# A change to a kernel

A Trainium2 kernel in raw Bass. Each change is traced through the code before it is run; then its result is given, and at the end why.

## The inputs

From the reference program:

~~~python
kernel_name = 'mk_adaln_d1_jaxref_r4_2ade34'
~~~

The reference program's inputs, by name, type and shape:

~~~text
L0_attn_x: float32 [2, 2048, 256]
L0_attn_qkv_w: float32 [768, 256]
L0_attn_out_w: float32 [256, 256]
L0_attn_hex_w: float32 [6, 256]
L0_attn_hamming_lambda_logit: float32 []
L0_attn_q6_w: float32 [6, 256]
L0_attn_transforms: float32 [7, 6, 6]
L0_attn_transform_weights: float32 [16, 7]
L0_attn_scale_logit: float32 []
L0_attn_sips_alpha: float32 [1]
L0_attn_sips_beta: float32 [1]
L0_ffn_rw1: float32 [256, 1024]
L0_ffn_rb1: float32 [1024]
L0_ffn_rw2: float32 [1024, 8]
L0_ffn_rb2: float32 [8]
L0_ffn_w1: float32 [8, 256, 1024]
L0_ffn_b1: float32 [8, 1024]
L0_ffn_w2: float32 [8, 1024, 256]
L0_ffn_b2: float32 [8, 256]
L0_c: float32 [2, 256]
L0_wmod: float32 [256, 1536]
~~~

## The kernel

This version passes the check below. Parts that the changes do not touch are left out, as marked.

~~~python
from contextlib import ExitStack
import concourse.bass as bass
from concourse import mybir
ACT = mybir.ActivationFunctionType
ALU = mybir.AluOpType
F32 = mybir.dt.float32
F32R = mybir.dt.float32r
U32 = mybir.dt.uint32
AX_X = mybir.AxisListType.X
ds = bass.ds
P = 128
B, T, D, H, HD, NT, HEX = 2, 2048, 256, 16, 16, 7, 6
NTOK = B * T
HID, E, TOPK = 1024, 8, 2
KC = D // P
BLK = 512
TPB = BLK // P
NBLK = T // BLK
NTILE = NTOK // P
HG = 4
NG = H // HG
NIT = B * NG
ROWS = 64
HROWS = 2 * HEX
BIAS_ROWS = 4 * HROWS + 2
VW = 32
SAFE = 60.0
EPS = 1e-5
NET = -(-(NTOK * TOPK // P + E) // 2) * 2
ROWS_E = NET * P
REGION = NTOK + P
VOID = E * REGION
PAY = D + 4
DIFF_PROB, SECOND_PROB, FIRST_EXPERT, TOKEN = range(D, PAY)
LW = 32
N_RBLK = B * NBLK
def diagonal_steps(qb):
    k = TPB * qb
    late = lambda j, column: (k + j, column, j * P, BLK - j * P)
    return [(qb, [late(0, 0)]), (qb, [late(3, 0), late(1, P)]), (qb, [late(2, 2 * P)])]
assert TPB == 4
STEPS = [step for qb in range(NBLK) for step in
         [(qb, [(kt, 0, 0, BLK)]) for kt in range(TPB * qb)] + diagonal_steps(qb)]
NSTEP = len(STEPS)
LAST_OF = {qb: max(s for s, (q, _) in enumerate(STEPS) if q == qb) for qb in range(NBLK)}
FIRST_OF = {qb: min(s for s, (q, _) in enumerate(STEPS) if q == qb) for qb in range(NBLK)}
LAST_USE = {c: max(s for s, (_, pieces) in enumerate(STEPS) if any(piece[0] // TPB == c for piece in pieces))
            for c in range(NBLK)}
DIAG = [s for s, (qb, pieces) in enumerate(STEPS) if pieces[0][0] >= TPB * qb]
PE_LEAD = 3
DVE_LEAD = 2
NBUF = 4
assert NSTEP % NBUF == 0
def first_column(step):
    return min(column for _, column, _, _ in STEPS[step][1])
def build(nc, a, out):
    dram = {}
    def scratch(name, shape, dt=F32):
        dram[name] = nc.dram_tensor(name, shape, dt, kind="Internal").ap()
    scratch("q_split", (B * H * 2 * HD, T))
    scratch("k_split", (B * H * 2 * HD, T))
    scratch("lat_split", (B * H * 4 * HEX, T))
    scratch("soft_split", (B * 4 * HEX, T))
    scratch("code_split", (B * 2 * 4 * HEX, T))
    scratch("guard_split", (B * H * 2, T))
    scratch("v_rows", (B * T, H * VW))
    scratch("o_t", (NIT * P, T))
    scratch("x_rows", (VOID + P, PAY))
    with ExitStack() as ctx:
        modrow = ctx.enter_context(nc.sbuf_tensor("modrow", [P, B * 6 * D], F32))
        ident = ctx.enter_context(nc.sbuf_tensor("ident", [P, P], F32))
        scal = ctx.enter_context(nc.sbuf_tensor("scal", [P, 16], F32))
        with ExitStack() as c2:
            x_sb = c2.enter_context(nc.sbuf_tensor("x_sb", [P, NTILE * D], F32))
            stats = c2.enter_context(nc.sbuf_tensor("stats", [P, NTILE * 2], F32))
            rstd = c2.enter_context(nc.sbuf_tensor("rstd", [P, NTILE], F32))
            lattice = c2.enter_context(nc.sbuf_tensor("lattice", [HEX, H * HEX], F32))
            stage_modulation(nc, a, modrow, ident, scal, x_sb, stats, rstd, lattice)
            stage_projection(nc, a, dram, modrow, ident, scal, x_sb, lattice)
        rows_sb = ctx.enter_context(nc.sbuf_tensor("rows_sb", [P, NTILE * PAY], F32))
        x_back = ctx.enter_context(nc.semaphore("x_back"))
        stage_attention(nc, a, dram, scal, rows_sb, x_back)
        sb = lambda scope, n, shape, dt=F32: scope.enter_context(nc.sbuf_tensor(n, shape, dt))
        tile_expert = sb(ctx, "tile_expert", [P, NET], U32)
        expert_f = sb(ctx, "expert_f", [P, NET])
        tile_row = sb(ctx, "tile_row", [P, NET], U32)
        token_f = sb(ctx, "token_f", [P, NTILE + 1])
        all_ones = sb(ctx, "all_ones", [P, P])
        pad_base = sb(ctx, "pad_base", [P, E])
        tile_first = sb(ctx, "tile_first", [P, NET])
        blank = sb(ctx, "blank", [P, PAY])
        pad_row = sb(ctx, "pad_row", [P, E], U32)
        w1_in = ctx.enter_context(nc.semaphore("w1_in"))
        w1 = sb(ctx, "w1", [P, E * KC * HID])
        with ExitStack() as c2:
            rw1 = sb(c2, "rw1", [P, KC * HID])
            rw1_hi = sb(c2, "rw1_hi", [P, KC * HID], F32R)
            rw1_lo = sb(c2, "rw1_lo", [P, KC * HID], F32R)
            rw2 = sb(c2, "rw2", [P, HID // P, LW])
            rb1 = sb(c2, "rb1", [P, HID // P])
            rb2 = sb(c2, "rb2", [P, E])
            before = sb(c2, "before", [P, P])
            expert_iota = sb(c2, "expert_iota", [P, E])
            region_base = sb(c2, "region_base", [P, E])
            router_weights = (rw1_hi, rw1_lo, rw2, rb1, rb2, before, all_ones, expert_iota, region_base)
            stats2 = sb(c2, "stats2", [P, NTILE * 2])
            rstd2 = sb(c2, "rstd2", [P, NTILE])
            stage_output(nc, a, dram, modrow, ident, rows_sb, stats2, rstd2, token_f, blank, out,
                         rw1, router_weights, pad_base, tile_first, x_back)
            stage_router(nc, a, dram, modrow, ident, rows_sb, stats2, rstd2, token_f, blank, w1, w1_in, out,
                         router_weights, pad_base, tile_first, tile_expert, expert_f, tile_row, pad_row)
        stage_experts(nc, a, dram, modrow, ident, tile_expert, expert_f, tile_row, w1, w1_in,
                      out)
HAM, SCALE, ALPHA, BETA, SIG_HAM, SIG_SCALE, HALF_LAM, LAT_SCALE, INV_BETA, ROOM = range(10)
def stage_modulation(nc, a, modrow, ident, scal, x_sb, stats, rstd, lattice):
    with ExitStack() as ctx:
        sb = lambda n, s, dt=F32: ctx.enter_context(nc.sbuf_tensor(n, s, dt))
        sem = lambda n: ctx.enter_context(nc.semaphore(n))
        wmod = sb("wmod", [P, KC, 6 * D])
        c_t = sb("c_t", [P, KC, B])
        c_silu = sb("c_silu", [P, KC, B])
        c_wide = sb("c_wide", [P, KC, B, P])
        bn = sb("bn", [P, NTILE, 6])
        shift = sb("shift", [P, NTILE])
        gate = sb("gate", [P, D])
        gate_abs = sb("gate_abs", [P, D])
        gate_sign = sb("gate_sign", [P, D])
        trans = sb("trans", [HEX, NT, HEX])
        tw = sb("tw", [HEX, H, NT])
        tw_max = sb("tw_max", [HEX, H])
        tw_sum = sb("tw_sum", [HEX, H])
        lat_term = sb("lat_term", [HEX, H, HEX])
        mod_ps = ctx.enter_context(nc.psum_tensor("mod_ps", [P, B * 6 * D], F32))
        XQ = 4
        c_in, w_in, small_in = sem("c_in"), sem("w_in"), sem("small_in")
        x_in = [sem(f"x_in{q}") for q in range(XQ)]
        shift_ready = sem("shift_ready")
        silu_done, wide_done, mod_done = sem("silu_done"), sem("wide_done"), sem("mod_done")
        var_ready, std_ready, exp_in_ready, exp_ready = (
            sem("var_ready"), sem("std_ready"), sem("exp_in_ready"), sem("exp_ready"))
        chain = sem("mod_chain")
        block = ctx.enter_context(nc.Block())
        def load_x(sp, q):
            n = NTILE // XQ
            sp.dma_start(x_sb[:, q * n * D:(q + 1) * n * D].rearrange("p (n d) -> p n d", d=D),
                         a["x"].rearrange("(n p) d -> p n d", p=P)[:, q * n:(q + 1) * n, :]).then_inc(x_in[q], 16)
        @block.sync
        def _(sp):
            sp.dma_start(c_t[:, :, :], a["c_t"].rearrange("(k p) b -> p k b", p=P)).then_inc(c_in, 16)
            sp.dma_start(ident[:, :], a["ident"]).then_inc(small_in, 16)
            sp.dma_start(scal[:, 0:4], a["scalars"].partition_broadcast(P)).then_inc(small_in, 16)
            sp.dma_start(trans[:, :, :], a["transforms"]).then_inc(small_in, 16)
            sp.dma_start(tw[:, :, :].rearrange("p h t -> p (h t)"),
                         a["transform_weights"].partition_broadcast(HEX)).then_inc(small_in, 16)
            load_x(sp, 0)
            sp.dma_start(wmod[:, :, :], a["wmod"].rearrange("(k p) n -> p k n", p=P)).then_inc(w_in, 16)
            for q in range(1, XQ):
                load_x(sp, q)
        @block.scalar
        def _(act):
            act.wait_ge(c_in, 16)
            act.activation(c_silu[:, :, :], c_t[:, :, :], ACT.Silu).then_inc(silu_done, 1)
            act.wait_ge(small_in, 64)
            act.activation(scal[:, SIG_HAM:SIG_SCALE + 1], scal[:, HAM:SCALE + 1], ACT.Exp,
                           scale=-1.0).then_inc(exp_ready, 1)
            act.wait_ge(exp_in_ready, 1)
            act.activation(tw[:, :, :], tw[:, :, :], ACT.Exp, scale=2.0).then_inc(exp_ready, 1)
            act.wait_ge(var_ready, 1)
            act.activation(rstd[:, :], rstd[:, :], ACT.Sqrt).then_inc(std_ready, 1)
            act.wait_ge(shift_ready, 1)
            for n in range(NTILE):
                tile = x_sb[:, n * D:(n + 1) * D]
                act.activation(tile, tile, ACT.Identity, bias=shift[:, n:n + 1], scale=rstd[:, n:n + 1])
        @block.tensor
        def _(pe):
            pe.wait_ge(w_in, 16)
            pe.wait_ge(wide_done, 1)
            for b in range(B):
                for n in range(3):
                    col = b * 6 * D + n * BLK
                    for k in range(KC):
                        mm = pe.matmul(mod_ps[:, col:col + BLK], c_wide[:, k, b, :],
                                       wmod[:, k, n * BLK:(n + 1) * BLK], start=(k == 0), stop=(k == KC - 1))
            mm.then_inc(mod_done, 1)
        @block.vector
        def _(dve):
            done = [0]
            def then_wait(ins):
                done[0] += 1
                ins.then_inc(chain, 1)
                dve.wait_ge(chain, done[0])
            dve.wait_ge(silu_done, 1)
            dve.tensor_copy(c_wide[:, :, :, :],
# ... lines 194 to 240 left out
            for b in range(B):
                for part in range(6):
                    cols = slice((b * 6 + part) * D, (b * 6 + part + 1) * D)
                    if part % 3 == 0:
                        dve.tensor_copy(modrow[:, cols], mod_ps[:, cols])
                    elif part % 3 == 1:
                        dve.tensor_scalar(modrow[:, cols], mod_ps[:, cols], 1.0, None, ALU.add)
                    else:
                        then_wait(dve.tensor_copy(gate[:, :], mod_ps[:, cols]))
# ... lines 250 to 252 left out
                        then_wait(dve.tensor_scalar(gate_sign[:, :], mod_ps[:, cols], 0.0, 2.0,
                                                    ALU.is_ge, ALU.mult))
                        then_wait(dve.scalar_tensor_tensor(modrow[:, cols], gate_sign[:, :], -1.0,
                                                           gate_abs[:, :], ALU.add, ALU.mult))
def stage_projection(nc, a, dram, modrow, ident, scal, x_sb, lattice):
    with ExitStack() as ctx:
        sb = lambda n, s, dt=F32: ctx.enter_context(nc.sbuf_tensor(n, s, dt))
        ps = lambda n, s: ctx.enter_context(nc.psum_tensor(n, s, F32))
        sem = lambda n: ctx.enter_context(nc.semaphore(n))
# ... lines 262 to 301 left out
        N_QK, N_W, N_S, N_L, N_G, N_V = 2, 4, 4, 4, 2, 1
        ST_0, TRANS_0, LO_0, LAT_0, V_0, GUARD_0, GMM_0, SABS_0, H_0 = 16, TPB, 4, 1, 1, 2, 1, 1, 1
        def part_rows(name, sides, parts, n, side, part, b, c):
            view = dram[name].rearrange("(z h q r) t -> z h q r t", h=sides, q=parts, r=n)
            return view[ds(b, 1), side, part, :, ds(c * BLK, BLK)].rearrange("z h r t -> (z h) r t")
        @block.sync
        def _(sp):
# ... lines 309 to 314 left out
            with sp.Fori(0, B) as b, sp.Fori(0, NBLK) as c:
# ... lines 316 to 336 left out
                sp.wait_ge(v_ready, i + (V_0 + 1))
                sp.dma_start(dram["v_rows"][ds(i * BLK, BLK), :].rearrange("(n p) v -> p n v", p=P),
                             v_st[:, :, :, :].rearrange("p t h v -> p t (h v)")).then_inc(st_v, 16)
                sp.wait_ge(g_ready, i + 1)
# ... lines 341 to 347 left out
        def _(pool):
            pool.sem_inc(h_ready, H_0)
            with pool.Fori(0, B) as b, pool.Fori(0, NBLK) as c:
                for t in range(TPB):
                    tile = b * (NBLK * TPB) + c * TPB + t
                    pool.wait_ge(h_ready, tile + H_0)
                    pool.sem_inc(waited, 1)
                    pool.tensor_tensor(xm[:, :], x_sb[:, ds(tile * D, D)], modrow[:, ds(b * (6 * D) + D, D)],
                                       ALU.mult).then_inc(norm_step, 1)
                    pool.wait_ge(norm_step, tile + 1)
                    pool.wait_ge(transposed, tile + (TRANS_0 - TPB + 1))
                    pool.sem_inc(waited, 1)
                    pool.tensor_tensor(h[:, t, :], xm[:, :], modrow[:, ds(b * (6 * D), D)],
                                       ALU.add).then_inc(h_ready, 1)
        @block.tensor
        def _(pe):
# ... lines 364 to 366 left out
            with pe.Fori(0, B * NBLK) as i:
                pe.wait_ge(v_ready, i + V_0)
                for t in range(TPB):
                    pe.wait_ge(h_ready, i * TPB + (t + 1 + H_0))
                    for k in range(KC):
                        tr = pe.transpose(tv_ps[:, k * BLK + t * P:k * BLK + (t + 1) * P],
                                          h[:, t, k * P:(k + 1) * P], ident[:, :])
                    tr.then_inc(transposed, 1)
                pe.wait_ge(h_t_ready, i + 1)
# ... lines 376 to 466 left out
def stage_attention(nc, a, dram, scal, rows_sb, x_back):
    with ExitStack() as ctx:
        sb = lambda n, s, dt=F32: ctx.enter_context(nc.sbuf_tensor(n, s, dt))
        ps = lambda n, s: ctx.enter_context(nc.psum_tensor(n, s, F32))
        sem = lambda n: ctx.enter_context(nc.semaphore(n))
# ... lines 472 to 475 left out
        v_sb = sb("v_sb", [P, T // P, HG * VW])
        probs = sb("probs", [P, NBUF, HG, BLK])
        o_sb = sb("o_sb", [P, 2, BLK])
        raw_ps = ps("raw_ps", [P, HG, BLK])
# ... lines 480 to 490 left out
        N_LOADS = 6 + 4 + 3 + 1 + 1
        PV_0, TANH_0, SUM_0, O_0, ST_0 = NSTEP, 1, 2, 1, 16
        def load_block(sp, it, c):
            cols = slice(c * BLK, (c + 1) * BLK)
            load = lambda dst, src: sp.dma_start(dst.bitcast(F32), src).then_inc(loaded[c], 16)
            heads = lambda name, n: dram[name][ds(it * (HG * n), HG * n), cols]
            k_rows = heads("k_split", 2 * HD).rearrange("(j z s r) t -> z s r j t", z=2, s=2, r=HD)
            q_rows = heads("q_split", 2 * HD).rearrange("(j z r) t -> z r j t", z=2, r=2 * HD)
# ... lines 499 to 509 left out
            load(u_mv[0:n, :, cols], heads("lat_split", n).rearrange("(j r) t -> r j t", r=n))
            soft = dram["soft_split"][ds(it // NG * n, n), cols]
            load(u_mv[n:2 * n, :, cols], soft.rearrange("r (o t) -> r o t", o=1).broadcast_to([n, HG, BLK]))
            load(u_mv[2 * n:BIAS_ROWS, :, cols], heads("guard_split", 2).rearrange("(j r) t -> r j t", r=2))
            load(w_st[0:2 * n, cols], dram["code_split"][ds(it // NG * (2 * n), 2 * n), cols])
            sp.dma_start(v_sb[:, c * TPB:(c + 1) * TPB, :],
                         dram["v_rows"][ds(it // NG * T + c * BLK, BLK), ds(it % NG * (HG * VW), HG * VW)
                                        ].rearrange("(n p) v -> p n v", p=P)
                         ).then_inc(loaded[c], 16)
        def store_out(sp, it, qb):
            sp.wait_ge(o_ready, it * NBLK + (O_0 + qb + 1))
            sp.dma_start(dram["o_t"][ds(it * P, P), qb * BLK:(qb + 1) * BLK],
                         o_sb[:, qb % 2, :]).then_inc(o_stored[qb % 2], 16)
        @block.sync
# ... lines 524 to 532 left out
            def iteration(it, last):
                for qb in range(NBLK):
                    if qb == NBLK - 1 and not last:
                        for c in range(NBLK):
                            load_block(sp, it + 1, c)
                    store_out(sp, it, qb)
# ... lines 539 to 544 left out
        def _(pool):
# ... lines 546 to 548 left out
            with pool.Fori(0, NIT) as it:
                for s in DIAG:
                    pool.wait_ge(exp_ready, it * NSTEP + (s + 1))
                    pool.sem_inc(waited, 1)
                    for _, column, _, _ in STEPS[s][1]:
                        tri = probs[:, s % NBUF, :, column:column + P]
                        mask = pool.affine_select(out=tri, in_=tri, compare_op=ALU.is_ge, fill=0.0, base=0,
                                                  pattern=[[0, HG], [1, P]], channel_multiplier=-1)
                    mask.then_inc(mask_ready, 1)
        @block.tensor
        def _(pe):
            pe.sem_inc(pv_mm, PV_0)
            def raw_scores(it, s):
                qb, pieces = STEPS[s]
                if s == FIRST_OF[qb]:
                    pe.wait_ge(loaded[qb], it * (16 * N_LOADS) + 16 * N_LOADS)
                pe.wait_ge(tanh_ready, it * NSTEP + (s + TANH_0))
                for kt, column, query, width in pieces:
                    for hd in range(HG):
                        mm = pe.matmul(raw_ps[:, hd, column:column + width],
                                       k_st[:, hd // 2, kt * P:(kt + 1) * P],
                                       q_mv[:, hd, qb * BLK + query:qb * BLK + query + width],
                                       start=True, stop=True)
                mm.then_inc(raw_mm, 1)
            def bilinear(it, s, heads):
                qb, pieces = STEPS[s]
                for hd in heads:
                    pe.wait_ge(sum_ready, it * (HG * NSTEP) + (HG * s + hd - 1 + SUM_0))
                    for kt, column, query, width in pieces:
                        mm = pe.matmul(bil_ps[:, hd % 2, column:column + width], w_st[:, kt * P:(kt + 1) * P],
                                       u_mv[:, hd, qb * BLK + query:qb * BLK + query + width],
                                       start=True, stop=True)
                    mm.then_inc(bil_mm, 1)
            def weighted_values(it, s):
# ... lines 583 to 589 left out
                for kt, column, query, width in pieces:
                    for hd in range(HG):
                        mm = pe.matmul(o_ps[hd * VW:(hd + 1) * VW, query:query + width],
                                       v_sb[:, kt, hd * VW:(hd + 1) * VW],
                                       probs[:, s % NBUF, hd, column:column + width],
                                       start=(s == FIRST_OF[qb]), stop=(s == LAST_OF[qb]))
                mm.then_inc(pv_mm, 1)
            FIRST_TWO, LAST_TWO = (0, 1), (2, 3)
            for s in range(PE_LEAD):
                raw_scores(0, s)
                if s:
                    bilinear(0, s - 1, LAST_TWO)
                bilinear(0, s, FIRST_TWO)
            def iteration(it, last):
                for s in range(NSTEP):
                    at = lambda n: (it, n) if n < NSTEP else None if last else (it + 1, n - NSTEP)
                    if at(s + PE_LEAD):
                        raw_scores(*at(s + PE_LEAD))
                    if at(s + PE_LEAD - 1):
                        bilinear(*at(s + PE_LEAD - 1), LAST_TWO)
                    weighted_values(it, s)
                    if at(s + PE_LEAD):
                        bilinear(*at(s + PE_LEAD), FIRST_TWO)
            with pe.Fori(0, NIT - 1) as it:
                iteration(it, False)
            iteration(NIT - 1, True)
        @block.scalar
        def _(act):
            act.sem_inc(tanh_ready, TANH_0)
            def tanh(it, s):
                first = first_column(s)
                act.wait_ge(raw_mm, it * NSTEP + (s + 1))
                act.wait_ge(pv_mm, it * NSTEP + (PV_0 + s + 1 - NBUF))
                act.activation(probs[:, s % NBUF, :, first:BLK], raw_ps[:, :, first:BLK], ACT.Tanh
                               ).then_inc(tanh_ready, 1)
            def exp(it, s):
                first = first_column(s)
                act.wait_ge(sum_ready, it * (HG * NSTEP) + (HG * (s + 1) + SUM_0))
                scores = probs[:, s % NBUF, :, first:BLK]
                act.activation(scores, scores, ACT.Exp).then_inc(exp_ready, 1)
            tanh(0, 0)
            def iteration(it, last):
                for s in range(NSTEP):
                    if s + 1 < NSTEP:
                        tanh(it, s + 1)
                    elif not last:
                        tanh(it + 1, 0)
                    exp(it, s)
# ... lines 638 to 641 left out
        def _(dve):
# ... lines 643 to 646 left out
            def score_sums(it, s):
                first = first_column(s)
                dve.wait_ge(tanh_ready, it * NSTEP + (s + 1 + TANH_0))
                for hd in range(HG):
                    dve.wait_ge(bil_mm, it * (HG * NSTEP) + (HG * s + hd + 1))
                    scores = probs[:, s % NBUF, hd, first:BLK]
                    dve.scalar_tensor_tensor(scores, scores, scal[:, ALPHA:ALPHA + 1],
                                             bil_ps[:, hd % 2, first:BLK], ALU.mult, ALU.add
                                             ).then_inc(sum_ready, 1)
            def evacuate(it, qb):
                dve.wait_ge(pv_mm, it * NSTEP + (PV_0 + LAST_OF[qb] + 1))
                dve.wait_ge(o_stored[qb % 2], it * (16 * NBLK // 2) + (16 * (qb // 2) + ST_0))
                dve.tensor_copy(o_sb[:, qb % 2, :], o_ps[:, :]).then_inc(o_ready, 1)
            for s in range(DVE_LEAD):
                score_sums(0, s)
            def iteration(it, last):
                for s in range(NSTEP):
                    ahead = s + DVE_LEAD
                    if ahead < NSTEP:
                        score_sums(it, ahead)
                    elif not last:
                        score_sums(it + 1, ahead - NSTEP)
                    if s == LAST_OF[STEPS[s][0]]:
                        evacuate(it, STEPS[s][0])
# ... lines 671 to 673 left out
def skewed(eng, total, lag, unroll, emit):
    peeled = -(-lag // unroll) * unroll
    for m in range(peeled):
        emit(m, m, lambda k: 0 <= m - k < total)
    with eng.Fori(peeled // unroll, total // unroll) as i:
        for u in range(unroll):
            emit(i * unroll + u, u, lambda k: True)
    for m in range(total, total + lag):
        emit(m, m, lambda k: 0 <= m - k < total)
def stage_output(nc, a, dram, modrow, ident, rows_sb, stats2, rstd2, token_f, blank, out, rw1, router_weights,
                 pad_base, tile_first, x_back):
    with ExitStack() as ctx:
        sb = lambda n, s, dt=F32: ctx.enter_context(nc.sbuf_tensor(n, s, dt))
        ps = lambda n, s: ctx.enter_context(nc.psum_tensor(n, s, F32))
        sem = lambda n: ctx.enter_context(nc.semaphore(n))
        OB = 4
# ... lines 690 to 701 left out
        rw1_hi, rw1_lo, rw2, rb1, rb2, before, all_ones, expert_iota, region_base = router_weights
# ... lines 703 to 711 left out
        def _(sp):
            ov = dram["o_t"].rearrange("(z g p) t -> z p g t", g=NG, p=P)
            def load(m, u, active):
                if active(0):
                    sp.wait_ge(o_tr_mm, m + (OTR_0 - OB + 1))
                    sp.sem_inc(waited, 1)
                    src = ov[ds(m // (NBLK * TPB), 1), :, :, ds(m % (NBLK * TPB) * P, P)]
                    sp.dma_start(o_t[:, u % OB, :, :], src.rearrange("z p g t -> (z p) g t")
                                 ).then_inc(o_in[u % OB], 16)
# ... lines 721 to 740 left out
            sp.wait_ge(blank_ready, 2)
            sp.dma_start(dram["x_rows"][VOID:VOID + P, :], blank[:, :]).then_inc(blank_stored, 16)
            sp.dma_start(out[NTOK:NTOK + P, :], blank[:, 0:D]).then_inc(blank_stored, 16)
            sp.wait_ge(blank_stored, 32)
        @block.tensor
        def _(pe):
# ... lines 747 to 750 left out
            def step(m, u, active):
                if active(0):
                    pe.wait_ge(o_in[u % OB], (m // OB) * 16 + 16)
                    pe.wait_ge(attn_ready, m + (ATTN_0 - 1))
                    for g in range(NG):
                        tr = pe.transpose(o_tr_ps[:, u % 2, g * P:(g + 1) * P], o_t[:, u % OB, g, :], ident[:, :])
                    tr.then_inc(o_tr_mm, 1)
                if active(1):
# ... lines 759 to 761 left out
                    for k in range(KC):
                        tr = pe.transpose(a_tr_ps[:, p, k * P:(k + 1) * P], attn[:, p, k * P:(k + 1) * P],
                                          ident[:, :])
                    tr.then_inc(a_tr_mm, 1)
                if active(2):
# ... lines 767 to 775 left out
        def _(act):
            act.sem_inc(attn_t_ready, ATT_0)
            with act.Fori(0, NTILE // 2) as i:
                for p in range(2):
                    n = i * 2 + p
                    act.wait_ge(a_tr_mm, n + (ATR_0 + 1))
                    act.wait_ge(proj_mm, n + (PROJ_0 - 1))
                    act.activation(attn_t[:, p, :], a_tr_ps[:, p, 0:D], ACT.Copy).then_inc(attn_t_ready, 1)
            act.wait_ge(var_ready, 1)
            act.activation(rstd2[:, :], rstd2[:, :], ACT.Sqrt).then_inc(std_ready, 1)
        @block.gpsimd
        def _(pool):
            pool.sem_inc(x1_ready, X1_0)
            pool.memset(rw2[:, :, :], 0.0).then_inc(rw2_zeroed, 1)
            pool.wait_ge(rw_in, 160)
            pool.tensor_copy(rw1_hi[:, :], rw1[:, :]).then_inc(rw1_split, 1)
            pool.wait_ge(rw1_split, 1)
            pool.tensor_tensor(rw1_lo[:, :], rw1[:, :], rw1_hi[:, :].bitcast(F32), ALU.subtract)
            pool.wait_ge(x_back, 16)
            with pool.Fori(0, NTILE) as n:
                pool.wait_ge(gated_ready, n + (GATED_0 + 1))
                x1 = rows_sb[:, ds(n * PAY, D)]
                pool.tensor_tensor(x1, x1, gated[:, :], ALU.add).then_inc(x1_ready, 1)
        @block.vector
        def _(dve):
# ... lines 801 to 807 left out
            def step(m, u, active):
# ... lines 809 to 818 left out
                if active(2):
                    n = m - 2
                    dve.wait_ge(proj_mm, n + (PROJ_0 + 1))
                    dve.wait_ge(x1_ready, n + X1_0)
                    gate = modrow[:, ds(n // (NBLK * TPB) * (6 * D) + 2 * D, D)]
                    dve.tensor_tensor(gated[:, :], proj_ps[:, u % 2, 0:D], gate, ALU.mult).then_inc(gated_ready, 1)
                if active(3):
# ... lines 826 to 840 left out
def stage_router(nc, a, dram, modrow, ident, rows_sb, stats2, rstd2, token_f, blank, w1, w1_in, out,
                 router_weights, pad_base, tile_first, tile_expert, expert_f, tile_row, pad_row):
    with ExitStack() as ctx:
        sb = lambda n, s, dt=F32: ctx.enter_context(nc.sbuf_tensor(n, s, dt))
        ps = lambda n, s: ctx.enter_context(nc.psum_tensor(n, s, F32))
        sem = lambda n: ctx.enter_context(nc.semaphore(n))
        HC = HID // P
        SLOTS = TPB * TOPK
        rw1_hi, rw1_lo, rw2, rb1, rb2, before, all_ones, expert_iota, region_base = router_weights
# ... lines 850 to 859 left out
        index8 = sb("index8", [P, TPB, E], U32)
        index_f = sb("index_f", [P, TPB, TOPK])
        hot = sb("r_hot", [P, TPB, TOPK, E])
        both = sb("r_both", [P, TPB, E])
        seen = sb("seen", [P, TPB + 1, E])
        row = sb("r_row", [P, TPB, E])
        picked = sb("r_picked", [P, TPB, TOPK, E])
        place_f = sb("place_f", [P, SLOTS])
        place = sb("place", [P, NTILE * TOPK], U32)
        HB = 3
        tr_ps = ps("tr_ps", [P, KC, BLK])
# ... lines 871 to 877 left out
        start = sb("start", [P, 2, E])
        passed = sb("passed", [P, NET, E])
        skipped = sb("skipped", [P, E])
        row_f = sb("row_f", [P, NET])
        waited = sem("r_waited")
        scattered, sums_mm, chain, pads_ready = (
# ... lines 884 to 894 left out
        N_RANK = TPB + 4
        N_ROW = 4
        bank_before = lambda hc: hc - HB if hc >= HB else max(
            h for h in range(HC) if h % HB == hc % HB) - HC
        def block_rows(m):
            return rows_sb[:, ds(m * (TPB * PAY), TPB * PAY)].rearrange("p (t d) -> p t d", d=PAY)
        @block.sync
        def _(sp):
            sp.dma_start(out[0:NTOK, :].rearrange("(n p) d -> p n d", p=P),
                         rows_sb[:, :].rearrange("p (n d) -> p n d", d=PAY)[:, :, 0:D]).then_inc(x1_stored, 16)
            w1v = w1[:, :].rearrange("p (e k n) -> p e k n", e=E, k=KC)
            for e in range(E):
                sp.dma_start(w1v[:, e], a["w1"][e].rearrange("(k p) n -> p k n", p=P)).then_inc(w1_in, 16)
        @block.tensor
        def _(pe):
            def step(m, u, active):
                if active(4):
                    pe.wait_ge(log_ready, m - 4 + (LOG_0 + 1))
                    pe.transpose(lgt_ps[:, 0:P], log_sb[:, :], ident[:, :]).then_inc(lgt_mm, 1)
                if active(5):
                    n = m - 5
# ... lines 916 to 930 left out
                if active(1):
# ... lines 932 to 934 left out
                    for t in range(TPB):
                        for k in range(KC):
                            tr = pe.transpose(tr_ps[:, k, t * P:(t + 1) * P],
                                              h2_blk[:, p, t, k * P:(k + 1) * P], ident[:, :])
                    tr.then_inc(tr_mm, 1)
                if active(2):
# ... lines 941 to 979 left out
        def _(pool):
            for n in range(N_RBLK):
                pool.wait_ge(h2_kept, n + 1 + H2K_0)
                pool.wait_ge(place_ready, n + 1 + PL_0)
                for t in range(TPB):
                    for s in range(TOPK):
                        tile = n * TPB + t
                        j = tile * TOPK + s
                        pool.indirect_dma_start(dram["x_rows"],
                                                bass.IndirectOffsetOnAxis(ap=place[:, j:j + 1], axis=0),
                                                rows_sb[:, tile * PAY:(tile + 1) * PAY], None).then_inc(scattered, 16)
            pool.wait_ge(pads_ready, 1)
            for e in range(E):
                pool.indirect_dma_start(dram["x_rows"], bass.IndirectOffsetOnAxis(ap=pad_row[:, e:e + 1], axis=0),
                                        blank[:, :], None).then_inc(scattered, 16)
            pool.wait_ge(scattered, 16 * (NTILE * TOPK + E))
        @block.vector
        def _(dve):
            def place_rows(n):
# ... lines 999 to 1002 left out
                dve.wait_ge(row_step, n * N_ROW + 1)
                for s in range(TOPK):
                    dve.tensor_tensor(picked[:, :, s, :], hot[:, :, s, :], row[:, :, :], ALU.mult
                                      ).then_inc(row_step, 1)
# ... lines 1007 to 1020 left out
            def choose(n):
# ... lines 1022 to 1034 left out
                dve.tensor_tensor(logit_diff[:, :], top8[:, :, 0], top8[:, :, 1], ALU.subtract
                                  ).then_inc(logit_diff_ready, 1)
                dve.tensor_copy(index_f[:, :, :], index8[:, :, 0:TOPK]).then_inc(rank_step, 1)
                dve.wait_ge(rank_step, n * N_RANK + 1)
                dve.tensor_tensor(hot[:, :, :, :].rearrange("p t s e -> p (t s) e"),
# ... lines 1040 to 1048 left out
                    dve.tensor_tensor(seen[:, t + 1, :], seen[:, t, :], both[:, t, :], ALU.add
                                      ).then_inc(rank_step, 1)
            def normalise(m, u):
                dve.wait_ge(tr_mm, m + (TR_0 - 1))
                dve.wait_ge(h2_kept, m + (H2K_0 - 1))
                for t in range(TPB):
                    tile = m * TPB + t
                    mod = m // NBLK * (6 * D)
                    dve.tensor_scalar(xn[:, 0, :], rows_sb[:, ds(tile * PAY, D)], rstd2[:, ds(tile, 1)],
                                      stats2[:, ds(tile * 2, 1)], ALU.mult, ALU.add).then_inc(ln_step, 1)
                    dve.wait_ge(ln_step, tile * 2 + 1)
                    dve.wait_ge(h2_ready, tile + H2_0)
                    dve.tensor_tensor(xn[:, 1, :], xn[:, 0, :], modrow[:, ds(mod + 4 * D, D)],
                                      ALU.mult).then_inc(ln_step, 1)
                    dve.wait_ge(ln_step, tile * 2 + 2)
                    dve.tensor_tensor(h2_blk[:, u % 2, t, :], xn[:, 1, :], modrow[:, ds(mod + 3 * D, D)],
                                      ALU.add).then_inc(h2_ready, 1)
            def step(m, u, active):
                if active(5):
                    place_rows(m - 5)
                if active(4):
                    choose(m - 4)
                if active(3):
                    n = m - 3
                    dve.wait_ge(log_mm, n + (LOGM_0 + 1))
                    dve.tensor_copy(log_sb[:, :], log_ps[:, 0:P]).then_inc(log_ready, 1)
                if active(1):
                    n, p = m - 1, (u - 1) % 2
                    dve.wait_ge(tr_mm, n + (TR_0 + 1))
                    dve.wait_ge(hid_mm, n * HC + (HIDM_0 - HC))
                    dve.tensor_copy(h2_hi[:, p, :, :], tr_ps[:, :, :]).then_inc(h2_t_step, 1)
                    dve.wait_ge(h2_t_step, n * 2 + (H2T_0 + 1))
                    dve.tensor_tensor(h2_lo[:, p, :, :], tr_ps[:, :, :], h2_hi[:, p, :, :].bitcast(F32),
                                      ALU.subtract).then_inc(h2_t_step, 1)
                if active(0):
                    normalise(m, u)
            dve.sem_inc(h2_ready, H2_0)
            dve.sem_inc(h2_t_step, H2T_0)
            dve.sem_inc(log_ready, LOG_0)
            dve.sem_inc(place_ready, PL_0)
            dve.memset(seen[:, :, :], 0.0).then_inc(seen_ready, 1)
            dve.tensor_copy(rows_sb[:, :].rearrange("p (n d) -> p n d", d=PAY)[:, :, TOKEN], token_f[:, 0:NTILE])
            dve.wait_ge(seen_ready, 1)
            skewed(dve, N_RBLK, 5, 2, step)
            done = [0]
            def then_wait(ins):
                done[0] += 1
                ins.then_inc(chain, 1)
                dve.wait_ge(chain, done[0])
            wide = lambda ap, shape: ap.broadcast_to(shape)
            dve.wait_ge(sums_mm, 1)
            dve.tensor_tensor(pad_row[:, :], rank_ps[:, TPB * E:TPB * E + E], pad_base[:, :], ALU.add
                              ).then_inc(pads_ready, 1)
            then_wait(dve.tensor_scalar(count[:, :], rank_ps[:, TPB * E:TPB * E + E], float(P - 1), None, ALU.add))
            then_wait(dve.tensor_copy(count_i[:, :], count[:, :]))
            then_wait(dve.tensor_scalar(count_i[:, :], count_i[:, :], 7, 7, ALU.logical_shift_right,
                                        ALU.logical_shift_left))
            then_wait(dve.tensor_copy(padded[:, :], count_i[:, :]))
            then_wait(dve.tensor_copy(start[:, 0, :], padded[:, :]))
            side = 0
            for d in (1, 2, 4):
                dve.tensor_copy(start[:, 1 - side, 0:d], start[:, side, 0:d])
                then_wait(dve.tensor_tensor(start[:, 1 - side, d:], start[:, side, d:],
                                            start[:, side, 0:E - d], ALU.add))
                side = 1 - side
            ends = start[:, side, :]
            then_wait(dve.tensor_scalar(tile_first[:, :], tile_first[:, :], float(P), None, ALU.mult))
            then_wait(dve.tensor_tensor(passed[:, :, :],
                                        wide(tile_first[:, :].rearrange("p (n o) -> p n o", o=1), [P, NET, E]),
                                        wide(ends.rearrange("p (o e) -> p o e", o=1), [P, NET, E]), ALU.is_ge))
            then_wait(dve.tensor_reduce(expert_f[:, :], passed[:, :, :], AX_X, ALU.add))
            then_wait(dve.tensor_scalar(expert_f[:, :], expert_f[:, :], float(E - 1), None, ALU.min))
            dve.tensor_copy(tile_expert[:, :], expert_f[:, :])
            then_wait(dve.tensor_scalar(skipped[:, :], padded[:, :], -1.0, float(REGION), ALU.mult, ALU.add))
            then_wait(dve.tensor_tensor(passed[:, :, :], passed[:, :, :],
                                        wide(skipped[:, :].rearrange("p (o e) -> p o e", o=1), [P, NET, E]),
                                        ALU.mult))
            then_wait(dve.tensor_reduce(row_f[:, :], passed[:, :, :], AX_X, ALU.add))
            then_wait(dve.tensor_tensor(row_f[:, :], row_f[:, :], tile_first[:, :], ALU.add))
            dve.tensor_scalar(tile_row[:, :], row_f[:, :], float(VOID), None, ALU.min)
def stage_experts(nc, a, dram, modrow, ident, tile_expert, expert_f, tile_row, w1, w1_in,
                  out):
    with ExitStack() as ctx:
        sb = lambda n, s, dt=F32: ctx.enter_context(nc.sbuf_tensor(n, s, dt))
        ps = lambda n, s: ctx.enter_context(nc.psum_tensor(n, s, F32))
        sem = lambda n: ctx.enter_context(nc.semaphore(n))
        HC = HID // P
        w2 = sb("w2", [P, E * HID // P * D])
        b1 = sb("b1", [P, E * HID // P])
        b2 = sb("b2", [P, E * D])
        rows = sb("rows", [P, 2, PAY])
        TR = 4
        late = sb("late", [P, TR])
        share = sb("share", [P, 2, TR])
        token = sb("token", [P, TR], U32)
        gate = sb("gate2", [P, D])
        rows_t = sb("rows_t", [P, 2, D])
        hid = sb("hid", [P, 2, HID])
        hid_t = sb("hid_t", [P, 2, HID])
        y = sb("y", [P, 2, D])
        x_tr_ps = ps("x_tr_ps", [P, BLK])
        fc1_ps = ps("fc1_ps", [P, HID])
        h_tr_ps = ps("h_tr_ps", [P, HID])
        fc2_ps = ps("fc2_ps", [P, BLK])
        rows_in = [sem(f"rows_in{p}") for p in range(2)]
        b1_in, w2_in = sem("b1_in"), sem("w2_in")
        added, y_free = sem("added"), sem("y_free")
        gate_diff_ready, gate_ready, y_sum_ready, share_step, meta_ready, waited = (
            sem("gate_diff_ready"), sem("gate_ready3"), sem("y_sum_ready"), sem("share_step"), sem("meta_ready"),
            sem("e_waited"))
        waited_dve = sem("e_waited_dve")
        x_tr_mm, rows_t_ready, fc1_mm, hid_ready, h_tr_mm, hid_t_ready, fc2_mm, y_ready = (
            sem("x_tr_mm"), sem("rows_t_ready"), sem("fc1_mm"), sem("hid_ready"), sem("h_tr_mm"),
            sem("hid_t_ready"), sem("fc2_mm"), sem("y_ready"))
        block = ctx.enter_context(nc.Block())
        XTR_0, RT_0, FC1_0, HID_0, HTR_0, HT_0, FC2_0, YS_0, Y_0, META_0, FREE_0 = 2, 1, 2, 1, 2, 1, 2, 1, TR, 2, TR
        @block.sync
        def _(sp):
            def step(m, u, active):
                if active(0):
                    sp.wait_ge(x_tr_mm, m + (XTR_0 - 1))
                    sp.wait_ge(meta_ready, m + (META_0 - 1))
                    row = sp.value_load(tile_row[0:1, ds(m, 1)], min_val=0, max_val=VOID)
                    sp.dma_start(rows[:, u % 2, :], dram["x_rows"][ds(row, P), :]).then_inc(rows_in[u % 2], 16)
            skewed(sp, NET, 0, 2, step)
        @block.gpsimd
        def _(pool):
            pool.sem_inc(y_free, FREE_0)
            with pool.Fori(0, NET // TR) as i:
                for u in range(TR):
                    n = i * TR + u
                    pool.wait_ge(y_ready, n + (Y_0 + 1))
                    pool.sem_inc(waited, 1)
                    pool.indirect_dma_start(out, bass.IndirectOffsetOnAxis(ap=token[:, u:u + 1], axis=0),
                                            y[:, u % 2, :], None, compute_op=ALU.add).then_inc(added, 16)
                    pool.wait_ge(added, n * 16 + 16)
                    pool.sem_inc(y_free, 1)
        @block.tensor
        def _(pe):
            pe.sem_inc(x_tr_mm, XTR_0)
            pe.sem_inc(fc1_mm, FC1_0)
            pe.sem_inc(h_tr_mm, HTR_0)
            pe.sem_inc(fc2_mm, FC2_0)
            pe.wait_ge(w1_in, 16 * E)
            def expert_of(n):
                return pe.value_load(tile_expert[0:1, ds(n, 1)], min_val=0, max_val=E - 1)
            def step(m, u, active):
                if active(0):
                    pe.wait_ge(rows_in[u % 2], (m // 2) * 16 + 16)
                    pe.wait_ge(rows_t_ready, m + RT_0)
                    for k in range(KC):
                        tr = pe.transpose(x_tr_ps[:, k * P:(k + 1) * P], rows[:, u % 2, k * P:(k + 1) * P],
                                          ident[:, :])
                    tr.then_inc(x_tr_mm, 1)
                if active(1):
                    n, p = m - 1, (u - 1) % 2
                    e = expert_of(n)
                    pe.wait_ge(rows_t_ready, n + (RT_0 + 1))
                    pe.wait_ge(hid_ready, n + HID_0)
                    for half in range(HID // BLK):
                        for k in range(KC):
                            mm = pe.matmul(fc1_ps[:, half * BLK:(half + 1) * BLK], rows_t[:, p, k * P:(k + 1) * P],
                                           w1[:, ds(e * (KC * HID) + (k * HID + half * BLK), BLK)],
                                           start=(k == 0), stop=(k == KC - 1))
                    mm.then_inc(fc1_mm, 1)
                if active(2):
                    n, p = m - 2, u % 2
                    pe.wait_ge(hid_ready, n + (HID_0 + 1))
                    pe.wait_ge(hid_t_ready, n + HT_0)
                    for hc in range(HC):
                        tr = pe.transpose(h_tr_ps[:, hc * P:(hc + 1) * P], hid[:, p, hc * P:(hc + 1) * P],
                                          ident[:, :])
                    tr.then_inc(h_tr_mm, 1)
                if active(3):
# ... lines 1223 to 1231 left out
                    mm.then_inc(fc2_mm, 1)
            skewed(pe, NET, 3, 2, step)
        @block.scalar
        def _(act):
# ... lines 1236 to 1242 left out
            def step(m, u, active):
                if active(2):
                    n, p = m - 2, u % 2
                    act.wait_ge(h_tr_mm, n + (HTR_0 + 1))
                    act.wait_ge(fc2_mm, n + (FC2_0 - 1))
                    e = act.value_load(tile_expert[0:1, ds(n, 1)], min_val=0, max_val=E - 1)
                    for hc in range(HC):
                        cols = slice(hc * P, (hc + 1) * P)
                        silu = act.activation(hid_t[:, p, cols], h_tr_ps[:, cols], ACT.Silu,
                                              bias=b1[:, ds(e * HC + hc, 1)])
                    silu.then_inc(hid_t_ready, 1)
            skewed(act, NET, 2, 2, step)
        @block.vector
        def _(dve):
# ... lines 1257 to 1260 left out
            dve.sem_inc(meta_ready, META_0)
            gates = [modrow[:, (6 * b + 5) * D:(6 * b + 6) * D] for b in range(B)]
            dve.tensor_tensor(gates[1], gates[1], gates[0], ALU.subtract).then_inc(gate_diff_ready, 1)
            dve.wait_ge(gate_diff_ready, 1)
            def expert_of(n):
                return dve.value_load(tile_expert[0:1, ds(n, 1)], min_val=0, max_val=E - 1)
            def step(m, u, active):
                if active(0):
# ... lines 1269 to 1276 left out
                if active(3):
                    n, p, k = m - 3, (u - 3) % 2, (u - 3) % TR
                    e = expert_of(n)
                    dve.wait_ge(y_ready, n + Y_0)
# ... lines 1281 to 1290 left out
                if active(0):
                    k = u % TR
                    col = lambda c: rows[:, u % 2, c:c + 1]
                    dve.wait_ge(rows_in[u % 2], (m // 2) * 16 + 16)
                    dve.wait_ge(y_ready, m + (Y_0 - TR + 1))
                    dve.wait_ge(y_free, m + (FREE_0 - TR + 1))
                    dve.sem_inc(waited_dve, 1)
                    dve.tensor_scalar(late[:, k:k + 1], col(TOKEN), float(T), None, ALU.is_ge)
                    dve.tensor_copy(token[:, k:k + 1], col(TOKEN))
                    dve.tensor_scalar(share[:, 0, k:k + 1], col(FIRST_EXPERT), expert_f[:, ds(m, 1)],
                                      col(DIFF_PROB), ALU.is_equal, ALU.mult).then_inc(share_step, 1)
                    dve.wait_ge(share_step, m + 1)
                    dve.tensor_tensor(share[:, 1, k:k + 1], share[:, 0, k:k + 1], col(SECOND_PROB), ALU.add
                                      ).then_inc(meta_ready, 1)
            skewed(dve, NET, 3, TR, step)
INPUTS = ["x", "c_t", "wmod", "ident", "scalars", "transforms", "transform_weights", "qkv_wt", "code_wt",
          "head_sum", "soft_sum", "out_wt", "rw1", "rw2", "rb1_cols", "rb2", "before", "ones", "iota",
          "region_base", "pad_base", "token_rows",
          "w1", "w2", "b1_cols", "b2"]
def kernel(**inputs):
    import numpy as np
# ... lines 1312 to 1317 left out
    given = {
        "x": flat(arr("attn_x").reshape(NTOK, D)),
        "c_t": flat(arr("c").T),
        "wmod": flat(arr("wmod")),
# ... lines 1322 to 1330 left out
        "rb2": flat(arr("ffn_rb2")),
        "w1": flat(arr("ffn_w1")),
        "w2": flat(arr("ffn_w2")),
        "b1_cols": flat(arr("ffn_b1").reshape(E * HID // P, P).T),
        "b2": flat(arr("ffn_b2").reshape(E * D)),
        "ident": np.eye(P, dtype=np.float32),
        "head_sum": np.repeat(np.eye(H, dtype=np.float32), HEX, axis=0),
        "soft_sum": np.repeat(np.array([[0.0], [1.0]], np.float32), HEX, axis=0).repeat(H, axis=1),
        "before": np.triu(np.ones((P, P), np.float32), 1),
        "ones": np.ones((P, P), np.float32),
        "iota": np.arange(NET, dtype=np.float32),
        "region_base": np.arange(E, dtype=np.float32) * REGION,
        "token_rows": (np.arange(P)[:, None] + np.arange(NTILE + 1)[None, :] * P).astype(np.float32),
# ... lines 1344 to 1347 left out
    a = {name: nc.dram_tensor(f"in_{name}", given[name].shape, F32, kind="ExternalInput").ap() for name in INPUTS}
    out = nc.dram_tensor("out", (NTOK + P, D), F32, kind="ExternalOutput").ap()
    build(nc, a, out)
    r = run_bass_kernel_spmd(nc, [arrays], core_ids=[0])
    return r.results[0]["out"][:NTOK].reshape(B, T, D)
~~~

## The check

Each version is built for the chip and then run in the instruction-level simulator with its race detector on. The run must end, and the outputs must be finite and agree with the reference within bounds. A version can fail by a data race, a semaphore race, a deadlock, NaN or inf, wrong values, a read of memory that it has not written, or a refusal by the build. The simulator fills memory that was never written with NaN and refuses most reads of bytes that still belong to an earlier tile. The race detector takes semaphore waits and drains, with what follows from them, as order. Queue order serves between TensorE's matmuls and transposes, except in the row-tile case below; on another engine it does not order a compute instruction's write after an earlier compute instruction's read, whatever the distance. It also counts as data races, when nothing orders them, two engines on one PSUM bank and 32-partition quadrant, reads included; two matmuls from different row tiles of one tiling mode into one bank and quadrant; and two Pool instructions in which different Q7 cores both read or both write the same 16 partitions, the cores being counted from each operand's start partition. A wait on an engine's compute instruction covers its earlier compute instructions. Most reads of SBUF or PSUM bytes last written under another tensor's name are refused, padding included.

## Change 1, to the kernel above

~~~diff
--- before.py
+++ after.py
@@ -47,9 +47,9 @@
 LAST_USE = {c: max(s for s, (_, pieces) in enumerate(STEPS) if any(piece[0] // TPB == c for piece in pieces))
             for c in range(NBLK)}
 DIAG = [s for s, (qb, pieces) in enumerate(STEPS) if pieces[0][0] >= TPB * qb]
-PE_LEAD = 3
+PE_LEAD = 4
 DVE_LEAD = 2
-NBUF = 4
+NBUF = 6
 assert NSTEP % NBUF == 0
 def first_column(step):
     return min(column for _, column, _, _ in STEPS[step][1])
~~~

### Trace

1. Diff, in order.
 - `PE_LEAD` goes from 3 to 4. It sets the prologue `for s in range(PE_LEAD)` and the steps `s + PE_LEAD`, `s + PE_LEAD - 1` on the tensor queue, touching `raw_ps`, `bil_ps`, `raw_mm`, `bil_mm`.
 - `NBUF` goes from 4 to 6. It sets the shape of `probs`, the slot `s % NBUF`, and the `pv_mm` wait in `tanh`.

2. The assert. `STEPS` holds 4·qb + 3 entries per block: 3, 7, 11, 15, so `NSTEP` = 36. 36 % 6 = 0, so `assert NSTEP % NBUF == 0` holds. `LAST_OF` = {0: 2, 1: 9, 2: 20, 3: 35}.

3. Space. `probs` grows from 4·4·512·4 = 32 KiB to 48 KiB per partition. Printed or inferable neighbours are `modrow` 12 KiB, `ident` 0.5, `rows_sb` 32.5, `v_sb` 8, `o_sb` 4. The declarations of `k_st`, `q_mv`, `w_st` and `u_mv` are left out. With their indexed widths as f32 (16, 32, 8, 32 KiB) the sum is about 193 KiB, under the roughly 208 KiB usable that the Trainium skill gives for SBUF. The exact total cannot be formed, yet nothing printed points to an overflow.

4. Slot reuse in `probs`. Does `tanh(s)` overwrite a slot still being read? It waits `pv_mm >= it * NSTEP + (PV_0 + s + 1 - NBUF)`. With PV_0 = 36 already added, s = 6 in iteration 0 requires 37, one completed `weighted_values`, which is step 0, the earlier user of slot 0. At s = 0 of iteration 1 it requires 36 + 36 - 5 = 67, meaning 31 completed, so step 30, also slot 0, is finished. The guard scales with `NBUF`; this closes.

5. `raw_ps` has one buffer. `raw_scores(s)` waits `tanh_ready` for s + 1, that is, s tanhs done, so `tanh(s-1)` has read the banks. The order holds for any lead; the remaining question is whether the wait can be met.

6. Prologue by hand. PE issues raw(0), bil(0, heads 0,1), raw(1), bil(0, 2,3), bil(1, 0,1), raw(2), bil(1, 2,3), bil(2, 0,1), raw(3), bil(2, 2,3), bil(3, 0,1). raw(3) needs tanh(2), which follows exp(0) on the scalar queue; exp(0) needs the four sums of step 0, which DVE does first. bil(2, head 2) needs `sum_ready` count 9, sum(2, head 0), issued by DVE in its trip s = 0 with no evacuation before it. bil(3, head 1) needs count 12, the end of step 2. All met.

7. PE trip s = 0: raw(4) needs tanh(3), after exp(1): met. bil(3, head 2) needs count 13, sum(3, 0), in DVE trip 1: met, as no evacuation stands at s = 0. `weighted_values(0)` follows exp and mask of step 0; its own waits are left out, but nothing rests on them. Trip s = 1: raw(5) needs tanh(4), after exp(2); bil(4, head 2) needs count 17, sum(4, 0), which DVE trip 2 issues before its evacuation: met. bil(5, heads 0,1) needs counts 19 and 20, also step 4: met.

8. PE trip s = 2. raw(6) needs tanh(5), behind exp(3): reachable, and tanh(5) needs `pv_mm >= 36`. Then bil(5, LAST_TWO) for head 2 waits `it * (HG * NSTEP) + (HG * s + hd - 1 + SUM_0)` = 20 + 2 - 1 + 2 = 23, a count of 21: sum(5, head 0). Who issues it? DVE trip s = 3, since `ahead = s + DVE_LEAD` and `DVE_LEAD` is still 2. Can DVE reach trip 3?

9. DVE trip 2 issues `score_sums(0, 4)` and then, because `s == LAST_OF[STEPS[s][0]]` (2 == LAST_OF[0]), `evacuate(0, 0)`. That waits `pv_mm >= 36 + 2 + 1 = 39`, requiring `weighted_values(0, 2)`. On PE that call sits after `bilinear(*at(s + PE_LEAD - 1), LAST_TWO)` in the same trip, the very call held in step 8. PE waits for sum(5, 0); DVE cannot issue it before the evacuation; the evacuation waits for PE.

10. Could another queue break the cycle? `sum_ready` is raised only by `score_sums` on DVE, apart from its initial offset SUM_0, whose code is left out and which the prologue already counts. `pv_mm` is raised only by PE and the initial PV_0. Per the Trainium skill's TensorE page, matmuls start and complete in program order, so `weighted_values(2)` cannot pass bil(5). With the old lead of 3, the call at trip 2 was bil(4, LAST_TWO), fed by `score_sums(4)` ahead of the evacuation; the cycle arises from a PE lead two beyond DVE's.

11. Weighing: assert, slot reuse and the score buffers close. The cycle at trip 2 of the first iteration is certain on every schedule, and nothing printed before it races or reads unwritten bytes. The forecast is a hang in the attention stage, with PE waiting on `sum_ready` and DVE on `pv_mm`.

Verdict before the run: it deadlocks (chance of passing: 3 in 100).

### Result

The version deadlocked.

~~~text
DeadlockException: Deadlock detected!
simulate(): machine quiescent with 8 timeline(s) still parked — deadlock:
  Core 0: DVE waits for PE, PE waits for DVE.
  The program has branches, so an instruction said to be still to come may never run.
  Core 0: DVE is stuck at I-9037 (FusedRegOps, just before kernel.py:659): pv_mm (Sem159) is 38 and must be >= 39. PE I-1391 (Matmult, kernel.py:592) adds 1 on each pass of its loop, and PE is stuck in that loop at I-1444; 71 more instructions would add to it.
  Core 0: PE is stuck at I-1444 (Matmult, kernel.py:578): sum_ready (Sem161) is 22 and must be >= 23. DVE I-3750 (TensorScalarPtr, kernel.py:653) adds 1 on each pass of its loop, and DVE is stuck in that loop at I-9037; 279 more instructions would add to it.
  Core 0: SP is stuck at I-8982 (FusedRegOps, just before kernel.py:521): o_ready (Sem164) is 1 and must be >= 2. DVE I-3809 (TensorCopy, kernel.py:659) would add 1, but comes 1 instruction after I-9037, where DVE is stuck; 7 more instructions would add to it.
  Core 0: PL is stuck at I-1246 (EventSemaphore, just before kernel.py:555): exp_ready2 (Sem162) is 5 and must be >= 8. ACT I-3152 (Activation, kernel.py:629) adds 1 on each pass of its loop, and ACT is stuck in that loop at I-3207; 71 more instructions would add to it.
  Core 0: ACT is stuck at I-3207 (Activation, kernel.py:629): sum_ready (Sem161) is 22 and must be >= 26. DVE I-3750 (TensorScalarPtr, kernel.py:653) adds 1
~~~

## Trying a fix

Steps 8 to 10 found it: PE at `sum_ready` 22 of 23 awaits `score_sums(0, 5)`, while DVE at `pv_mm` 38 of 39 awaits `weighted_values(0, 2)`. Raising `DVE_LEAD` to 3 supplies those sums before the evacuation and keeps both changed values. The message's ACT line is cut.

~~~diff
--- before.py
+++ after.py
@@ -49,5 +49,5 @@
 DIAG = [s for s, (qb, pieces) in enumerate(STEPS) if pieces[0][0] >= TPB * qb]
 PE_LEAD = 4
-DVE_LEAD = 2
+DVE_LEAD = 3
 NBUF = 6
 assert NSTEP % NBUF == 0
~~~

DVE trip 2 now issues `score_sums(0, 5)` before `evacuate(0, 0)`; its inputs, tanh(5) and bil(5), do not depend on `weighted_values(0, 2)`. The same holds at steps 9, 20 and 35, across iterations too. Six `probs` slots exceed the lead, and every guard counts absolute steps. No space is added. The remaining risk is a left-out wait in the loads or in `weighted_values` tuned to the old leads. Chance of passing: 90 in 100.

The patched version passed the check.

The run confirms that a third vector step of lead ends the hang and that the six slots of `probs` serve to the end; the version was not run on a chip. The patch cures the fault and keeps both changed values; the vector queue now issues one more step of sums ahead of each evacuation but the last of the final iteration. "every guard counts absolute steps" is too wide: `loaded` counts DMA increments, and some guards are left out.

## Why change 1 failed

The rule comes from the code: at a block's last step s, PE needs sums of step s + PE_LEAD - 1 before `weighted_values`, and the vector queue has issued up to s + DVE_LEAD before its evacuation, so PE_LEAD - 1 must not exceed DVE_LEAD. Before the change both were 2, which protected these lines.

A chip would hang too (not run): these are real semaphore waits, and the Trainium skill names an unsatisfiable set of waits as a cause of hangs.

The trace in hindsight. The forecast was right. Steps 8, 9 and 10 decided it, and they hold: the two waits that block each other are those that the message names.

Step 3 rested on inferred widths for left-out declarations, and step 7 on unseen waits in `weighted_values`. The failing run reached attention and completed steps 0 and 1 of `weighted_values`, which settles both doubts as far as the hang. Step 6 did not list that raw(3) also waits on `loaded[1]`, whose first loads are left out; the run passed that wait. The unseen start value of `sum_ready` is settled by the count after five steps of four sums. The slot reuse of step 4 was tested only as far as the hang in that run; the patched version ran it to the end.

To carry over. When a lead between two in-order queues grows, list what each queue must still issue before each wait on the other queue, here the evacuation at `LAST_OF`, and check that the other queue's wait is fed ahead of it; a larger buffer does not by itself lengthen the other queue's lead.
